# A change to a kernel

A Trainium2 kernel in Tile for eight cores. Each change is traced through the code before it is run; then its result is given, and at the end why.

## The inputs

From the reference program:

~~~python
kernel_name = 'mk_seq_preln_d1_jaxref_r4_bfd567'
~~~

The reference program's inputs, by name, type and shape, before any split over the cores:

~~~text
L0_attn_x: bfloat16 [2, 2048, 512]
L0_attn_CQ_w: bfloat16 [128, 512]
L0_attn_CQ_b: bfloat16 [128]
L0_attn_CQC_w: bfloat16 [0, 128]
L0_attn_CQC_b: bfloat16 [0]
L0_attn_CQR_w: bfloat16 [128, 512]
L0_attn_CQR_b: bfloat16 [128]
L0_attn_CKV_w: bfloat16 [128, 512]
L0_attn_CKV_b: bfloat16 [128]
L0_attn_CKR_w: bfloat16 [128, 512]
L0_attn_CKR_b: bfloat16 [128]
L0_attn_CKC_w: bfloat16 [0, 128]
L0_attn_CKC_b: bfloat16 [0]
L0_attn_CV_w: bfloat16 [128, 128]
L0_attn_CV_b: bfloat16 [128]
L0_attn_OUT_w: bfloat16 [512, 128]
L0_attn_OUT_b: bfloat16 [512]
L0_ffn_gate_w: bfloat16 [8, 512]
L0_ffn_w1: bfloat16 [8, 512, 352]
L0_ffn_w2: bfloat16 [8, 352, 512]
L0_ffn_w3: bfloat16 [8, 512, 352]
L0_ffn_sw1: bfloat16 [512, 352]
L0_ffn_sw2: bfloat16 [352, 512]
L0_ffn_sw3: bfloat16 [512, 352]
~~~

## The kernel

This version passes the check below. Parts that the changes do not touch are left out, as marked.

~~~python
import re
import numpy as np
from contextlib import ExitStack
import concourse.bass as bass
from concourse import mybir
from concourse.masks import make_identity
F = mybir.dt.float32
B = mybir.dt.bfloat16
E = mybir.EngineType
A = mybir.ActivationFunctionType
ALU = mybir.AluOpType
AX = mybir.AxisListType
GROUP = [list(range(8))]
H = 352
HP = 384
CAP = 64
I32 = mybir.dt.int32
SHIFT = 296.0
BOUND2 = 350464.0
NORM2 = 900.0
ORDER = """
3 4 11 46 12 5 15 13 18 14 16 7 21 19 17 9 24 22 20 6 28 25 23 29 31 32 35 36 26 27 V47 33 30 73 37 34 76 105
74 38 80 48 V39 77 81 75 83 53 78 86 8 79 84 43 82 89 10 54 85 55 87 93 50 90 161 96 94 97 91 88 92 100 V49
95 98 101 126 52 A51 102 99 57 129 58 103 V104 60 127 132 128 130 133 61 131 62 136 44 106 137 134 107 139
140 142 63 135 138 143 45 141 64 145 146 V65 108 149 66 150 147 220 67 241 152 68 242 144 243 148 156 69 153
110 151 182 157 111 154 113 70 183 185 155 158 159 188 186 A160 114 244 162 189 163 191 184 115 245 192 116
187 190 195 246 117 198 247 V118 196 199 193 119 201 249 164 194 197 204 120 202 71 A250 121 V248 208 205 72
200 166 122 251 203 209 167 A252 206 123 169 211 170 215 212 253 216 A254 291 213 207 292 210 217 214 171 218
269 172 173 293 V174 A219 A270 221 222 175 255 176 177 178 258 256 259 257 266 179 267 223 260 268 263 264
261 225 265 226 A262 297 228 124 A298 271 229 273 230 276 274 275 231 A272 281 277 232 282 125 278 A233 283
180 279 234 A280 235 236 284 285 286 294 295 237 181 296 287 319 238 V320 A288 301 V302 299 289 239 290 A300
240 303 391 341 392 A304 393 305 342 343 308 306 309 307 313 394 314 316 310 317 323 315 324 311 395 318 325
321 A312 369 326 396 A322 V370 327 331 332 397 334 328 333 335 347 399 349 A348 336 401 400 353 A350 450 V354
430 A451 403 V431 402 404 432 405 337 329 V433 A338 351 344 406 A330 345 407 V352 346 339 340 358 363 359 360
364 408 355 366 365 409 373 356 357 384 367 410 412 374 385 368 376 377 375 386 381 378 420 382 421 383 422
361 480 387 413 A362 A388 379 487 371 A380 428 A372 414 V429 423 426 424 V427 389 425 481 437 390 482 438 415
434 439 444 435 436 456 447 445 457 446 448 458 483 466 459 467 449 468 469 489 460 416 418 461 470 471 417
440 454 462 A441 A455 A463 419 484 452 491 A453 474 472 A475 464 V473 442 476 A465 V443 477 478 485 479 493
486
"""
def input_shard_spec():
    return {"L0_attn_x": ("core_a", ("core_b", "hbm"), None)}
def rope_tables():
    inv = 1.0 / 10000.0 ** (np.arange(0, 128, 2, dtype=np.float32) / np.float32(128))
    ang = np.arange(2048, dtype=np.float32)[None, :] * inv.astype(np.float32)[:, None]
    ang = np.concatenate([ang, ang], 0).astype(np.float64)
    sign = np.where(np.arange(128) < 64, -1.0, 1.0)[:, None]
    return np.stack([np.cos(ang), np.sin(ang) * sign], 1).astype(np.float32)
def kernel(tc, ins, outs):
    nc = tc.nc
    g = {k.replace("L0_attn_", "").replace("L0_ffn_", ""): v for k, v in ins.items()}
    out = outs[0]
    tab = nc.inline_tensor(rope_tables().reshape(128, 4096), name="rope_tab")
    aug = nc.inline_tensor(np.repeat(np.float32([[-SHIFT], [1.0]]), 2048, 1), name="aug_rows")
    pid = nc.gpsimd.partition_id()
    sh0 = (pid % 4) * 512
    SYNC = mybir.DependencyInfo(mybir.DependencyClass.Sync, mybir.DependencyReason.DATA)
    def after(later, earlier):
        tc.add_manual_dep(later.ins, earlier.ins.name, SYNC, reason="order")
    with ExitStack() as es:
        sb = es.enter_context(tc.sbuf_pool(name="sb", bufs=1))
        wk = es.enter_context(tc.sbuf_pool(name="wk", bufs=2))
        pS = es.enter_context(tc.psum_pool(name="pS", bufs=2))
        pA = es.enter_context(tc.psum_pool(name="pA", bufs=1))
        pH = es.enter_context(tc.psum_pool(name="pH", bufs=3))
        xs = sb.tile([128, 4, 512], B, name="xs")
        xv = g["x"][0].rearrange("(j p) d -> p j d", p=128)
        for j in (0, 2):
            nc.sync.dma_start(out=xs[:, j : j + 2, :], in_=xv[:, j : j + 2, :])
        wnat = sb.tile([128, 3, 512], B, name="wnat", tag="t_wnat")
        for i, n in enumerate(("CKR_w", "CQR_w", "CKV_w")):
            nc.sync.dma_start(out=wnat[:, i, :], in_=g[n][:, :])
        zer = sb.tile([128, 512], B, name="zer")
        nc.vector.memset(zer[:], 0.0)
        mhalf = sb.tile([128, 1], F, name="mhalf")
        nc.vector.memset(mhalf[:], -0.5)
        ones = sb.tile([1, 128], B, name="ones")
        nc.vector.memset(ones[:], 1.0)
        warm = sb.tile([128, 2], F, name="warm")
        nc.scalar.activation(warm[:, 0:1], mhalf[:], A.Gelu)
        ident = sb.tile([128, 128], B, name="ident")
        make_identity(nc, ident[:])
        cs = sb.tile([128, 2, 512], F, name="cs", tag="t_cs")
        nc.gpsimd.dma_start(out=cs[:], in_=tab[:, :].rearrange("p (t s) -> p t s", t=2)[:, :, bass.ds(sh0, 512)])
        rows = sb.tile([1, 1024], B, name="rows")
        for i, n in enumerate(("CKR_b", "CQR_b", "CKV_b", "CV_b")):
            nc.sync.dma_start(out=rows[:, 128 * i : 128 * i + 128], in_=g[n].rearrange("(o p) -> o p", o=1))
        cvn = sb.tile([128, 128], B, name="cvn")
        nc.sync.dma_start(out=cvn[:], in_=g["CV_w"][:, :])
        nc.sync.dma_start(out=rows[:, 512:1024], in_=g["OUT_b"].rearrange("(o p) -> o p", o=1))
        own = sb.tile([128, 4, 128], B, name="own")
        nc.sync.dma_start(out=own[:], in_=g["OUT_w"].rearrange("(k p) c -> p k c", p=128))
        gwn = sb.tile([8, 512], B, name="gwn")
        nc.sync.dma_start(out=gwn[:], in_=g["gate_w"][:, :])
        Va = sb.tile([128, 8, 4, 32], B, name="Va")
        QT = sb.tile([128, 8, 512], B, name="QT")
        KT = sb.tile([128, 8, 512], B, name="KT")
        nc.vector.memset(KT[:, 0:4], 0.0)
        nc.vector.memset(QT[:, 0:4], 0.0)
        def norm(src, dst):
            st = wk.tile([128, 6], F, name="st")
            mv = wk.tile([128, 2], F, name="mv")
            rs = wk.tile([128, 1], F, name="rs")
            nc.vector.bn_stats(st[:], src)
            nc.vector.bn_aggr(mv[:], st[:])
            nc.vector.tensor_scalar(rs[:], mv[:, 1:2], 1e-5, None, op0=ALU.add)
            p = nc.gpsimd.tensor_tensor(rs[:], rs[:], mhalf[:], op=ALU.pow)
            nc.vector.tensor_scalar(dst, src, mv[:, 0:1], rs[:], op0=ALU.subtract, op1=ALU.mult)
            return p
        def tr(n):
            return pH.tile([128, n, 128], B, name="tr", tag="h")
        dummy = pA.tile([128, 512], F, name="dummy", tag="acc")
        def keep_busy(n, rhs):
            for _ in range(n):
                nc.tensor.matmul(dummy[:], zer[:, 0:128], rhs, start=True, stop=True)
        keep_busy(10, zer[:])
        wT = sb.tile([128, 5, 4, 128], B, name="wT", tag="t_wT")
        for i in range(3):
            t = tr(4)
            for k in range(4):
                nc.tensor.transpose(t[:, k], wnat[:, i, k * 128 : (k + 1) * 128], ident[:])
            nc.scalar.copy(wT[:, i], t[:])
            if i < 2:
                nc.scalar.copy(wT[:, 3 + i, :, 0:64], t[:, :, 64:128])
                nc.scalar.copy(wT[:, 3 + i, :, 64:128], t[:, :, 0:64])
            keep_busy(2, wnat[:, i])
        xnT = sb.tile([128, 4, 512], B, name="xnT", tag="t_xnT")
        for j in range(4):
            xn = wk.tile([128, 512], B, name="xn")
            lastpow = norm(xs[:, j, :], xn[:])
            firstpow = lastpow if j == 0 else firstpow
            t = tr(4)
            for k in range(4):
                nc.tensor.transpose(t[:, k], xn[:, k * 128 : (k + 1) * 128], ident[:])
            last = (nc.vector.tensor_copy if j % 2 else nc.scalar.copy)(xnT[:, :, j * 128 : (j + 1) * 128], t[:])
            keep_busy(3, xn[:])
        for t, r, v in ((KT, 16, 1), (QT, 16, 0), (KT, 80, 1), (QT, 80, 0)):
            after(nc.gpsimd.dma_start(out=t[r : r + 1, 0:4], in_=aug[v : v + 1, :].rearrange("o (a f) -> o a f", f=512)), lastpow)
        bp = pH.tile([128, 5], F, name="bp", tag="h")
        for i in range(3):
            nc.tensor.matmul(bp[:, i : i + 1], rows[:, 128 * i : 128 * i + 128], ones[:, 0:1], start=True, stop=True)
        for i in range(2):
            nc.tensor.matmul(bp[0:64, 3 + i : 4 + i], rows[:, 128 * i + 64 : 128 * i + 128], ones[:, 0:1], start=True, stop=True)
            nc.tensor.matmul(bp[64:128, 3 + i : 4 + i], rows[:, 128 * i : 128 * i + 64], ones[:, 0:1], start=True, stop=True)
        bias = sb.tile([128, 5], F, name="bias")
        nc.scalar.copy(bias[:], bp[:])
        cvT = sb.tile([128, 128], B, name="cvT")
        t = tr(1)
        nc.tensor.transpose(t[:, 0], cvn[:], ident[:])
        nc.scalar.copy(cvT[:], t[:, 0])
        cvb = sb.tile([128, 128], F, name="cvb")
        t = pH.tile([128, 128], F, name="pcvb", tag="h")
        nc.tensor.matmul(t[:], ones[:], rows[:, 384:512], start=True, stop=True)
        nc.scalar.copy(cvb[:], t[:])
        def proj(pool, tag, i):
            p = pool.tile([128, 512], F, name="pp", tag=tag)
            for k in range(4):
                nc.tensor.matmul(p[:], wT[:, i, k], xnT[:, k], start=k == 0, stop=k == 3)
            return p
        hm = sb.tile([128, 8], B, name="hm")
        nc.gpsimd.memset(hm[:], 1.0)
        nc.gpsimd.affine_select(out=hm[:], in_=hm[:], pattern=[[-16, 8]], compare_op=ALU.is_ge, fill=0.0, base=0, channel_multiplier=1)
        nc.gpsimd.affine_select(out=hm[:], in_=hm[:], pattern=[[16, 8]], compare_op=ALU.is_ge, fill=0.0, base=15, channel_multiplier=-1)
        qk = sb.tile([128, 2, 512], B, name="qk")
        gelus = []
        ckv = sb.tile([128, 512], B, name="ckv")
        for i in range(2):
            pp = proj(pS, "s", i)
            tt = wk.tile([128, 2, 512], F, name="tt", tag="big")
            nc.vector.scalar_tensor_tensor(tt[:, 0], pp[:], bias[:, i : i + 1], cs[:, 0], op0=ALU.add, op1=ALU.mult)
            pp = proj(pH, "h", 3 + i)
            nc.vector.scalar_tensor_tensor(tt[:, 1], pp[:], bias[:, 3 + i : 4 + i], cs[:, 1], op0=ALU.add, op1=ALU.mult)
            nc.vector.tensor_tensor(tt[:, 0], tt[:, 0], tt[:, 1], op=ALU.add)
            gelus.append(nc.scalar.activation(qk[:, i], tt[:, 0], A.Gelu))
        p = proj(pS, "s", 2)
        gelus.append(nc.scalar.activation(ckv[:], p[:], A.Gelu, bias=bias[:, 2:3]))
        vs = sb.tile([128, 8, 4, 32], B, name="vs")
        nc.gpsimd.memset(vs[:, :, :, 16:32], 0.0)
        nc.gpsimd.memset(vs[:, :, :, 16:17], 1.0)
        pv = pH.tile([128, 4, 128], F, name="pv", tag="h")
        for j in range(4):
            nc.tensor.matmul(pv[:, j], ckv[:, j * 128 : (j + 1) * 128], cvT[:], start=True, stop=True)
        nc.vector.tensor_tensor(
            vs[:, :, :, 0:16], pv[:].rearrange("p j (s c) -> p s j c", c=16),
            cvb[:].rearrange("p (s o c) -> p s o c", s=8, o=1).to_broadcast([128, 8, 4, 16]), op=ALU.add)
        sq = sb.tile([128, 2, 512], B, name="sq")
        w = nc.scalar.activation(warm[:, 1:2], mhalf[:], A.Exp)
        for i in gelus:
            after(w, i)
        w1 = sb.tile([128, 9, 4, HP], B, name="w1")
        w3 = sb.tile([128, 9, 4, HP], B, name="w3")
        w2 = sb.tile([128, 9, 3, 512], B, name="w2")
        for w in (w1, w3):
            nc.gpsimd.memset(w[:, :, :, H:HP], 0.0)
        def load_weights(dep, *experts):
          for e in experts:
# ... lines 197 to 199 left out
            ds = [
                nc.sync.dma_start(out=w1[:, e, :, 0:H], in_=a.rearrange("(k p) h -> p k h", p=128)),
                nc.sync.dma_start(out=w3[:, e, :, 0:H], in_=c.rearrange("(k p) h -> p k h", p=128)),
                nc.sync.dma_start(out=w2[:, e, 0:2], in_=d[0:256].rearrange("(t p) d -> p t d", p=128)),
                nc.sync.dma_start(out=w2[0:96, e, 2], in_=d[256:352]),
            ]
            for i in ds:
                after(i, dep)
        load_weights(firstpow, 8, 0, 1)
        tri = sb.tile([128, 128], B, name="tri")
        nc.gpsimd.memset(tri[:], 1.0)
        nc.gpsimd.affine_select(out=tri[:], in_=tri[:], pattern=[[1, 128]], compare_op=ALU.is_gt, fill=0.0, base=0, channel_multiplier=-1)
        causal = sb.tile([128, 128], B, name="causal")
        nc.gpsimd.tensor_tensor(causal[:], tri[:], ident[:], op=ALU.add)
        slot = sb.tile([128, 128], F, name="slot")
        nc.gpsimd.iota(slot[:], pattern=[[1, 128]], base=-128, channel_multiplier=0, allow_small_or_imprecise_dtypes=True)
        slotb = sb.tile([128, 128], B, name="slotb")
        nc.gpsimd.tensor_copy(slotb[:], slot[:])
        owT = sb.tile([128, 4, 128], B, name="owT")
        gT = sb.tile([128, 4, 8], B, name="gT")
        ob = sb.tile([128, 512], B, name="ob")
        identf = sb.tile([128, 128], F, name="identf")
# ... lines 222 to 224 left out
        ao = sb.tile([128, 4, 8, 16], B, name="ao")
        mx = sb.tile([128, 3], F, name="mx")
        fl = sb.tile([1, 8], F, name="fl")
        ints = sb.tile([1, 8], I32, name="ints")
        flg = sb.tile([128, 3], F, name="flg")
        allf = sb.tile([128, 8, 3], F, name="allf")
        CORE = [E.PE, E.Activation, E.DVE, E.Pool]
        tail_mask = sb.tile([128, 128], F, name="tail_mask")
        nc.gpsimd.memset(tail_mask[:], 0.0)
        nc.gpsimd.affine_select(out=tail_mask[:], in_=tail_mask[:], pattern=[[-1, 128]], compare_op=ALU.is_ge, fill=-3e38, base=0, channel_multiplier=1)
        def true_max():
            m = wk.tile([128, 32, 32], B, name="rowmax", tag="big")
            nc.vector.memset(m[:], 0.0)
            keep = wk.tile([128, 1], F, name="keep")
# ... lines 239 to 241 left out
            for b in range(2):
                for qt in range(16):
                    c = 16 * b + qt
                    nk = (qt + 1) * 128
                    part = wk.tile([128, 6], F, name="part")
                    q = Qv[64 * b : 64 * b + 16, qt // 4, qt % 4, :]
                    for n, k0 in enumerate(range(0, nk, 512)):
                        w = min(512, nk - k0)
                        p = pS.tile([128, 2, 512], F, name="s", tag="s")
                        nc.tensor.matmul(p[:, 0, 0:w], q, KT[64 * b : 64 * b + 16, k0 // 512, 0:w], start=True, stop=True)
                        if k0 + w == nk:
                            d = wk.tile([128, 128], F, name="diag")
# ... lines 254 to 263 left out
            for i in range(4):
                t = pH.tile([128, 4, 128], B, name="mT", tag="h")
# ... lines 266 to 273 left out
            def __init__(self, eng, cost, fn, deps=(), acq=(), rel=(), prio=0.0, mode="f"):
                self.eng, self.cost, self.fn, self.mode, self.prio = eng, cost, fn, mode, prio
                self.deps = [d for d in deps if d is not None]
                self.acq, self.rel, self.end, self.slots = acq, rel, None, {}
                tasks.append(self)
        T = Task
        def copier(cost, dst, src, deps, acq=(), rel=(), prio=0.0):
            t = T("AV", cost, None, deps, acq, rel, prio)
            t.fn = lambda: (nc.vector.tensor_copy if t.eng == "V" else nc.scalar.copy)(dst(), src())
            return t
        def emit_in_order():
            for t in tasks:
                if t.fn:
                    t.fn()
            tasks.clear()
        def emit_scheduled():
            for e, n in re.findall(r"([AV]?)(\d+)", ORDER):
                t = tasks[int(n)]
                t.eng = e or t.eng
                if t.fn:
                    t.fn()
            tasks.clear()
        start_of, here, su = {}, {}, []
        oTs = [wk.tile([128, 2, 128], B, name="oT", bufs=4) for _ in range(4)]
        def attention(j):
            fill = bool(here)
            pr = 10 * j + 5
            d = {}
            lo = lambda kt: max(0, -(-(kt - j) // 4))
            groups, kt = [], 0
            while kt < 13 + j:
# ... lines 305 to 307 left out
            def unit(g, kts):
                i0 = lo(kts[0])
                na = 4 - i0
                n = len(kts)
                def S():
                    st = d["s", g] = pS.tile([128, 2, 512], F, name="s", tag="s")
                    sv = st[:, :, 0 : n * na * 128].rearrange("p b (n f) -> p b n f", n=n)
                    if fill and j < 1:
                        w = 256 if j == 0 else 256
                        for b in range(2):
                            nc.tensor.matmul(st[:, b, 0:w], zer[64 * b : 64 * b + 64, 0:128], zer[64 * b : 64 * b + 64, 0:w], start=True, stop=True)
                    for q, kt in enumerate(kts):
                        for b in range(2):
                            nc.tensor.matmul(
                                sv[:, b, q], Kv[64 * b : 64 * b + 64, kt // 4, kt % 4, :], Qv[64 * b : 64 * b + 64, i0:4, j, :], start=True, stop=True)
                def X():
                    pt = d["p", g] = wk.tile([128, 2, n, na, 128], B, name="pt", bufs=4)
                    nc.scalar.activation(pt[:].rearrange("p b n a f -> p b (n a f)"), d["s", g][:, :, 0 : n * na * 128], A.Exp, scale=0.25)
                def M(q):
                    pt = d["p", g]
                    if fill:
                        nc.vector.tensor_tensor(pt[:, :, q, 0], pt[:, :, q, 0], causal[:, None, :].to_broadcast([128, 2, 128]), op=ALU.mult)
                        return
                    nc.gpsimd.affine_select(
                        out=pt[:, :, q, 0], in_=pt[:, :, q, 0], pattern=[[0, 2], [1, 128]], compare_op=ALU.is_ge, fill=0.0, base=0, channel_multiplier=-1)
                def V():
                    if g == 0:
                        d["a"] = pA.tile([128, 2, 128], F, name="acc", tag="acc")
# ... lines 336 to 346 left out
                cols = n * na * 128
                ts = T("P", cols / 1950 + (0.18 if fill and j < 1 else 0.05), S, [d.get("S"), start_of.get("att")] + ([here["Q", j]] + [here["K", kt // 4] for kt in kts] if here else []), ["s", "pt"], prio=pr, mode="r")
                tx = T("A", 0.22 + cols * 2 * 0.00067, X, [ts], rel=[(ts, "s")], prio=pr)
                ms = [T("V" if fill else "G", 0.25, (lambda q=q: M(q)), [tx], prio=pr) for q, kt in enumerate(kts) if kt >= j and (kt - j) % 4 == 0]
                tv = T("P", n * (0.14 if na > 2 else 0.07) + 0.05, V, [tx, d.get("V"), here.get("V")] + ms, ["a"] if g == 0 else [], rel=[(ts, "pt")], prio=pr, mode="c")
                d["S"], d["V"] = ts, tv
# ... lines 353 to 355 left out
            for g, kts in enumerate(groups):
                unit(g, kts)
            start_of["att"] = d["S"]
            return copier((0.38, 0.36), lambda: oTs[j][:], lambda: d["a"][:], [d["V"]], rel=[(d["T"], "a")], prio=pr)
        Ar = sb.tile([128, 4, 8, 16], B, name="Ar")
        x1 = sb.tile([128, 4, 512], F, name="x1")
        xh = sb.tile([128, 4, 512], B, name="xh", tag="t_cs")
        xhT = sb.tile([128, 4, 4, 128], B, name="xhT", tag="t_wT")
        sel = sb.tile([128, 4, 8, CAP], B, name="sel", tag="t_xnT")
        swT = sb.tile([128, 4, 4, 128], B, name="swT", tag="t_wnat")
        res = sb.tile([128, 4, 512], B, name="res")
        allr = sb.tile([128, 2, 8, 512], B, name="allr")
        tps = sb.tile([128, 4, 8, 1], B, name="tps")
        cbs = sb.tile([128, 4, 8, 1], B, name="cbs")
        ov = sb.tile([128, 4, 8], F, name="ov")
        base = sb.tile([128, 5, 8], F, name="base")
        nc.gpsimd.memset(base[:, 0], 0.0)
        hot = sb.tile([128, 8], F, name="hot")
        hs_ = sb.tile([128, 4], F, name="hs_")
        flh = sb.tile([1, 8], F, name="flh")
        names = sb.tile([1, 8], F, name="names")
        nc.gpsimd.iota(names[:], pattern=[[1, 8]], base=0, channel_multiplier=0, allow_small_or_imprecise_dtypes=True)
        onesq = sb.tile([128, 128], B, name="onesq")
        nc.gpsimd.memset(onesq[:], 1.0)
        def setup(dep):
            d = {}
            def P1():
                d["o"] = pH.tile([128, 4, 128], B, name="tr", tag="h")
                for k in range(4):
                    nc.tensor.transpose(d["o"][:, k], own[:, k], ident[:])
            def P2():
                d["g"] = pH.tile([128, 4, 8], B, name="tg", tag="h")
                for k in range(4):
                    nc.tensor.transpose(d["g"][:, k], gwn[:, k * 128 : (k + 1) * 128], ident[0:8, 0:8])
            def P3():
                d["b"] = pH.tile([128, 512], F, name="pob", tag="h")
                nc.tensor.matmul(d["b"][:], ones[:], rows[:, 512:1024], start=True, stop=True)
            r = []
            for fn, k, dst, c, m in ((P3, "b", ob, 0.6, "f"), (P1, "o", owT, 0.33, "f"), (P2, "g", gT, 0.1, "f")):
                p = T("P", 0.27, fn, [dep], ["h"], prio=70, mode=m)
                r.append(copier((c, c), (lambda dst=dst: dst[:]), (lambda k=k: d[k][:]), [p], rel=[(p, "h")], prio=70))
            return r
        def norms(dep):
            d = {}
            def P():
                nb = d["nb"] = pH.tile([128, 2, 8, 4], F, name="nb", tag="h")
                for i in range(2):
                    for j in range(4):
                        nc.tensor.matmul(nb[:, i, :, j], sq[:, i, j * 128 : j * 128 + 128], hm[:], start=True, stop=True)
            a = T("G", 2.2, lambda: nc.gpsimd.tensor_tensor(sq[:], qk[:], qk[:], op=ALU.mult), [dep], prio=90)
            p = T("P", 0.25, P, [a], ["h"], prio=90)
            return T("V", 0.25, lambda: nc.vector.tensor_reduce(flg[:, 0:2], d["nb"][:].rearrange("p i s j -> p i (s j)"), axis=AX.X, op=ALU.max), [p], rel=[(p, "h")], prio=90)
        def verdict(dep):
            d = {}
            def P():
                d["t"] = pH.tile([1, 3, 128], F, name="mt", tag="h")
                for i in range(3):
                    nc.tensor.transpose(d["t"][:, i], mx[:, i : i + 1], identf[:])
            def V1():
                nc.vector.tensor_reduce(fl[:, 0:3], d["t"][:], axis=AX.X, op=ALU.max)
            def V2():
                nc.vector.tensor_tensor(fl[:, 3:4], fl[:, 0:1], fl[:, 1:2], op=ALU.mult)
                nc.vector.tensor_scalar(fl[:, 4:6], fl[:, 0:2], NORM2, None, op0=ALU.is_gt)
            def V3():
                nc.vector.scalar_tensor_tensor(fl[:, 3:4], fl[:, 3:4], BOUND2, fl[:, 2:3], op0=ALU.is_gt, op1=ALU.max)
            def V4():
                nc.vector.tensor_reduce(fl[:, 0:1], fl[:, 3:6], axis=AX.X, op=ALU.max)
            t = T("V", 0.2, lambda: nc.vector.tensor_reduce(mx[:], allf[:].rearrange("p r f -> p f r"), axis=AX.X, op=ALU.max), [dep], prio=230)
            p = T("P", 0.5, P, [t], ["h"], prio=230)
            v = T("V", 0.2, V1, [p], rel=[(p, "h")], prio=230)
            for fn in (V2, V3, V4, lambda: nc.vector.tensor_copy(ints[:, 0:1], fl[:, 0:1])):
                v = T("V", 0.15, fn, [v], prio=230)
            return v
        def post(j, at_done, base_done=None, fresh=True):
            pr = 10 * j + 6
            d = {}
            def P1():
                d["o"] = pH.tile([128, 2, 2, 2, 32], B, name="ot", tag="h")
                for i in range(2):
                    nc.tensor.transpose(d["o"][:, i].rearrange("p b r c -> p (b r c)"), oTs[j][:, i], ident[:])
            def V1():
                o = d["o"]
                rd = wk.tile([128, 2, 2, 2, 1], F, name="rd")
                nc.vector.reciprocal(rd[:], o[:, :, :, :, 16:17])
                for b in range(2):
                    nc.vector.tensor_tensor(
                        ao[:, j, 4 * b : 4 * b + 4].rearrange("p (h r) c -> p h r c", h=2), o[:, :, b, :, 0:16],
                        rd[:, :, b].to_broadcast([128, 2, 2, 16]), op=ALU.mult)
            def G1():
                with tc.collective(replica_groups=GROUP, shared_outs=[Ar[:, j]], sems=1) as cc:
                    n = cc.remote_dma_broadcast_einops(Ar[:, j], ao[:, j], remote_sem=cc.sems[0], rearrange="R P S F -> S P R F")
                    cc.wait_inc(cc.sems[0], n, acquire=[Ar[:, j]])
            def P2():
                d["t"] = pH.tile([128, 1, 128], B, name="tr", tag="h")
                nc.tensor.transpose(d["t"][:, 0], Ar[:, j].rearrange("p r c -> p (r c)"), ident[:])
            def V2():
                d["at"] = wk.tile([128, 128], B, name="at")
                i = nc.vector.tensor_copy(d["at"][:], d["t"][:, 0])
                if fresh:
                    load_weights(i, *{0: (5, 6), 1: (7,)}.get(j, ()))
            def P3():
                d["p"] = pH.tile([128, 512], F, name="o", tag="h")
                nc.tensor.matmul(d["p"][:], d["at"][:], owT[:].rearrange("p k c -> p (k c)"), start=True, stop=True)
            def V3():
                nc.vector.tensor_add(x1[:, j], d["p"][:], x1[:, j])
                st = wk.tile([128, 6], F, name="st")
                mv = d["mv"] = wk.tile([128, 2], F, name="mv")
                rs = d["rs"] = wk.tile([128, 1], F, name="rs")
                nc.vector.bn_stats(st[:], x1[:, j])
                nc.vector.bn_aggr(mv[:], st[:])
                nc.vector.tensor_scalar(rs[:], mv[:, 1:2], 1e-5, None, op0=ALU.add)
            def G3():
                nc.gpsimd.tensor_tensor(d["rs"][:], d["rs"][:], mhalf[:], op=ALU.pow)
            def V4():
                nc.vector.tensor_scalar(xh[:, j], x1[:, j], d["mv"][:, 0:1], d["rs"][:], op0=ALU.subtract, op1=ALU.mult)
            def P4():
                d["t4"] = pH.tile([128, 4, 128], B, name="tr", tag="h")
                for k in range(4):
                    nc.tensor.transpose(d["t4"][:, k], xh[:, j, k * 128 : (k + 1) * 128], ident[:])
            def P5():
                d["lg"] = pH.tile([128, 8], F, name="lg", tag="h")
                for k in range(4):
                    nc.tensor.matmul(d["lg"][:], xhT[:, j, k], gT[:, k], start=k == 0, stop=k == 3)
            def A5():
                d["sg"] = wk.tile([128, 8], F, name="sg")
                nc.scalar.activation(d["sg"][:], d["lg"][:], A.Tanh, scale=0.5)
            def V5():
                l = wk.tile([128, 8], F, name="l")
                m8 = wk.tile([128, 8], F, name="m8")
                d["ms"] = wk.tile([128, 8], B, name="ms")
                nc.vector.tensor_copy(l[:], d["lg"][:])
                nc.vector.max(m8[:], l[:])
                nc.vector.tensor_scalar(d["ms"][:], l[:], m8[:, 1:2], None, op0=ALU.is_ge)
            def P6():
                d["ps"] = pH.tile([128, 2, 8], F, name="ps", tag="h")
                nc.tensor.matmul(d["ps"][:, 0], tri[:], d["ms"][:], start=True, stop=True)
                nc.tensor.matmul(d["ps"][:, 1], onesq[:], d["ms"][:], start=True, stop=True)
            def V6():
                tp = tps[:, j]
                nc.vector.scalar_tensor_tensor(tp[:, :, 0], d["ms"][:], -128.0, d["ps"][:, 0], op0=ALU.mult, op1=ALU.add)
                nc.vector.tensor_scalar(ov[:, j], d["ps"][:, 1], -float(CAP), 0.0, op0=ALU.add, op1=ALU.max)
                nc.vector.tensor_tensor(
                    sel[:, j], slotb[:, None, 0:CAP].to_broadcast([128, 8, CAP]), tp.to_broadcast([128, 8, CAP]), op=ALU.is_equal)
            def V7():
                sg = d["sg"]
                dn = wk.tile([128, 1], F, name="dn")
                nc.vector.scalar_tensor_tensor(sg[:], sg[:], 1.0, d["ms"][:], op0=ALU.add, op1=ALU.mult)
                nc.vector.tensor_reduce(dn[:], sg[:], axis=AX.X, op=ALU.add)
                nc.vector.tensor_scalar(dn[:], dn[:], 2e-20, 0.8, op0=ALU.add, op1=ALU.mult)
                nc.vector.reciprocal(dn[:], dn[:])
                nc.vector.tensor_scalar(cbs[:, j, :, 0], sg[:], dn[:], None, op0=ALU.mult)
            def G7():
                d["sw"] = wk.tile([128, 8, CAP], B, name="sw")
                nc.gpsimd.tensor_tensor(d["sw"][:], sel[:, j], cbs[:, j].to_broadcast([128, 8, CAP]), op=ALU.mult)
                nc.gpsimd.tensor_tensor(base[:, j + 1], base[:, j], ov[:, j], op=ALU.add)
# ... lines 511 to 521 left out
            p4 = T("P", 0.22, P4, [v4], ["h"], prio=pr)
            v4b = copier((0.48, 0.33), lambda: xhT[:, j], lambda: d["t4"][:], [p4], rel=[(p4, "h")], prio=pr)
            p5 = T("P", 0.1, P5, [v4b], ["h"], prio=pr)
            a5 = T("A", 0.06, A5, [p5], prio=pr)
# ... lines 526 to 533 left out
        def routed(j, d, selv, y_extra, out, pr, wready=None, spare=False, deps=(), before=()):
            pool, tag, hk = (pS, "s", "s") if spare else (pH, "h", "h")
            r = {}
            def xc():
                if "xc" not in r:
                    r["xc"] = allr[:, 0, 0:4].rearrange("p k (e s) -> p k e s", e=8) if spare else wk.tile([128, 4, 8, CAP], B, name="xc", tag="big")
                return r["xc"]
            def ybt():
                if "yb" not in r:
                    r["yb"] = allr[:, 0, 4:8] if spare else wk.tile([128, 4, 512], B, name="yb", bufs=1)
                return r["yb"]
# ... lines 545 to 547 left out
            def gather(k):
                def P():
                    r["gp", k] = pool.tile([128, 8, CAP], F, name="gp", tag=tag)
                    nc.tensor.matmul(r["gp", k][:].rearrange("p e s -> p (e s)"), xh[:, j, k * 128 : (k + 1) * 128], selv().rearrange("p e s -> p (e s)"), start=True, stop=True)
                p = T("P", 0.27, P, [d["sel"]] + list(deps), [hk] + (["xc"] if k == 0 else []), prio=pr)
                c = copier((0.48, 0.6), lambda: xc()[:, k], lambda: r["gp", k][:], [p], rel=[(p, hk)], prio=pr)
                return p, c
            for k in range(4):
# ... lines 556 to 558 left out
            def hidden(e):
                def P():
                    hu = r["hu", e] = pool.tile([128, 2, 3, CAP], F, name="hs", tag=tag)
                    for v, w in enumerate((w1, w3)):
                        for ht in range(3):
                            for k in range(4):
                                nc.tensor.matmul(hu[:, v, ht], w[:, e, k, ht * 128 : ht * 128 + 128], xc()[:, k, e], start=k == 0, stop=k == 3)
                def A1():
                    r["th", e] = allr[:, 1, 1, 0 : 3 * CAP].rearrange("p (t s) -> p t s", t=3) if spare else wk.tile([128, 3, CAP], B, name="ths", bufs=3)
                    nc.scalar.activation(r["th", e][:], r["hu", e][:, 0], A.Tanh, scale=0.5)
                def V1():
                    hu = r["hu", e]
                    gg = r["g", e] = allr[:, 1, 2 + e % 4, 0 : 3 * CAP].rearrange("p (t s) -> p t s", t=3) if spare else wk.tile([128, 3, CAP], B, name="gs", bufs=8)
                    nc.vector.scalar_tensor_tensor(gg[:], r["th", e][:], 1.0, hu[:, 0], op0=ALU.add, op1=ALU.mult)
                    nc.vector.tensor_tensor(gg[:], gg[:], hu[:, 1], op=ALU.mult)
# ... lines 574 to 578 left out
            for c in range(4):
                pair = [hidden(2 * c), hidden(2 * c + 1)]
                if c == 1:
                    def PT():
                        r["t"] = pool.tile([128, 4, 128], B, name="tr", tag=tag)
                        for k in range(4):
                            nc.tensor.transpose(r["t"][:, k], d["sw"][:, 2 * k : 2 * k + 2].rearrange("p e s -> p (e s)"), ident[:])
                    pt_ = T("P", 0.26, PT, [d["swd"]], [hk], prio=pr)
                    ct = copier((0.48, 0.33), lambda: sT, lambda: r["t"][:], [pt_], rel=[(pt_, hk)] + ([(d["swd"], "sw")] if d["swd"].slots is not None and "sw" in d["swd"].acq else []), prio=pr)
                def down(lo, w, c=c, pair=pair):
                    def P():
                        ys = r["ys", c, lo] = pool.tile([128, w], F, name="ys", tag=tag)
                        for ht in range(3):
                            sz = 96 if ht == 2 else 128
                            for q in range(2):
                                nc.tensor.matmul(ys[64 * q : 64 * q + 64], r["g", 2 * c + q][0:sz, ht], w2[0:sz, 2 * c + q, ht, lo : lo + w], start=ht == 0, stop=ht == 2)
                    p = T("P", 0.8 * w / 512, P, [pair[0][1], pair[1][1]], [hk] + (["yb"] if c == 0 and lo == 0 and not spare else []),
                          rel=[] if spare or lo + w < 512 else [(pair[0][0], "gs"), (pair[1][0], "gs")], prio=pr + (lo > 0), mode="c")
                    return p, copier((0.27 + 0.21 * (w // 512), 0.33 + 0.27 * (w // 512)), lambda: ybt()[:, c, lo : lo + w], lambda: r["ys", c, lo][:], [p], rel=[(p, hk)], prio=pr)
                for n in range(parts):
                    p, cp = down(n * 512 // parts, 512 // parts)
# ... lines 600 to 602 left out
            def PY(lo, w):
                y = r["y", lo] = pool.tile([128, w], F, name="y", tag=tag)
                ex = y_extra()
                for n, (gg, q, ht) in enumerate(ex):
                    sz = 96 if ht == 2 else 128
                    nc.tensor.matmul(y[:], gg[0:sz, q], w2[0:sz, 8, ht, lo : lo + w], start=n == 0, stop=False)
                for c in range(4):
                    nc.tensor.matmul(y[:], sT[:, c], ybt()[:, c, lo : lo + w], start=c == 0 and not ex, stop=c == 3)
            extra_rel = d.get("gg_rel", []) if not spare else []
            ends, last = [], None
            for n in range(parts):
                w = 512 // parts
                py = last = T("P", 0.27 * (4 if spare else 7) / parts, (lambda lo=n * w: PY(lo, w)), outs_[n] + [ct, last] + (d.get("shared", []) if not spare else []) + list(before), [hk],
                              rel=([] if spare else [(firsty, "yb"), (first, "xc")]) + extra_rel if n == parts - 1 else [], prio=pr)
                ends.append(T("V", 0.62 / parts + (0.05 if parts > 1 else 0), (lambda lo=n * w: out(r["y", lo], lo, w)), [py], rel=[(py, hk)], prio=pr))
            return ends
        def moe(j, d, final, wready=None, before=()):
# ... lines 620 to 622 left out
            def half(hts):
                m = len(hts)
                r = {}
                def P():
                    hu = r["hu"] = pH.tile([128, 2, 2, 128], F, name="hu", tag="h")
                    for q, ht in enumerate(hts):
                        for v, w in enumerate((w1, w3)):
                            for k in range(4):
                                nc.tensor.matmul(hu[:, v, q], w[:, 8, k, ht * 128 : ht * 128 + 128], xhT[:, j, k], start=k == 0, stop=k == 3)
                def A1():
                    r["th"] = wk.tile([128, 2, 128], B, name="th", bufs=3)
                    nc.scalar.activation(r["th"][:, 0:m], r["hu"][:, 0, 0:m], A.Tanh, scale=0.5)
                def V1():
                    hu, th = r["hu"], r["th"]
                    gg = wk.tile([128, 2, 128], B, name="gg", bufs=4)
                    nc.vector.scalar_tensor_tensor(gg[:, 0:m], th[:, 0:m], 1.0, hu[:, 0, 0:m], op0=ALU.add, op1=ALU.mult)
                    nc.vector.scalar_tensor_tensor(gg[:, 0:m], gg[:, 0:m], 0.5, hu[:, 1, 0:m], op0=ALU.mult, op1=ALU.mult)
                    for q, ht in enumerate(hts):
                        sh.append((gg, q, ht))
# ... lines 642 to 647 left out
            half((2,))
            return routed(j, d, lambda: sel[:, j], lambda: sh, lambda y, lo, w: final(j, y, lo, w), pr, wready, before=before)
        def spill(pd, norms_done):
            pr = 112
            r = {}
            g7 = pd[3]["swd"]
            u = wk.tile([128, 2, 4, 8], F, name="u8")
            v = wk.tile([128, 2, 4, 1], F, name="v8")
            hb = hot[:, None, :].to_broadcast([128, 4, 8])
            def V1():
                nc.vector.tensor_reduce(hs_[:, 0:1], base[:, 4], axis=AX.X, op=ALU.max)
                nc.vector.tensor_reduce(hs_[:, 1:2], base[:, 4], axis=AX.X, op=ALU.add)
            def V2():
                nc.vector.tensor_scalar(hot[:], base[:, 4], hs_[:, 0:1], None, op0=ALU.is_ge)
                nc.vector.tensor_scalar(hs_[:, 2:3], hs_[:, 1:2], hs_[:, 0:1], None, op0=ALU.is_gt)
                nc.vector.scalar_tensor_tensor(u[:, 0], tps[:, :, :, 0], -float(CAP), base[:, 0:4], op0=ALU.is_ge, op1=ALU.mult)
            def V4():
                nc.vector.scalar_tensor_tensor(hs_[:, 3:4], hs_[:, 0:1], 0.0, flg[:, 2:3], op0=ALU.is_gt, op1=ALU.is_gt)
            def G4():
                nc.gpsimd.tensor_tensor(hot[:], hot[:], hs_[:, 3:4].to_broadcast([128, 8]), op=ALU.mult)
                nc.gpsimd.tensor_tensor(flh[:], hot[0:1], names[:], op=ALU.mult)
                nc.gpsimd.tensor_tensor(u[:, 0], u[:, 0], tps[:, :, :, 0], op=ALU.add)
                nc.gpsimd.tensor_tensor(u[:, 0], u[:, 0], hb, op=ALU.mult)
                nc.gpsimd.tensor_tensor(u[:, 1], cbs[:, :, :, 0], hb, op=ALU.mult)
            def V5():
                nc.vector.tensor_reduce(hs_[0:1, 3:4], flh[:], axis=AX.X, op=ALU.add)
                nc.vector.tensor_reduce(v[:, :, :, 0], u[:], axis=AX.X, op=ALU.add)
                nc.vector.tensor_copy(ints[:, 2:3], hs_[0:1, 3:4])
                s2 = r["s2"] = wk.tile([128, 2, 4, CAP], B, name="s2", tag="pt", bufs=4)
                nc.vector.tensor_tensor(
                    s2[:, 0], slotb[:, None, 128 - CAP : 128].to_broadcast([128, 4, CAP]), v[:, 0].to_broadcast([128, 4, CAP]), op=ALU.is_equal)
            def G5():
                s2 = r["s2"]
                nc.gpsimd.tensor_tensor(s2[:, 1], s2[:, 0], v[:, 1].to_broadcast([128, 4, CAP]), op=ALU.mult)
                with tc.collective(replica_groups=GROUP, shared_outs=[allf[:]], sems=1) as cc:
                    n = cc.remote_dma_broadcast_einops(allf[:], flg[:], remote_sem=cc.sems[0], repeat="R p f -> S p R f")
                    cc.wait_inc(cc.sems[0], n, acquire=[allf[:]])
            def P6():
                r["e"] = nc.values_load(ints[0:1, 2:3], engines=[E.PE], min_val=0, max_val=7)
                gp = r["gp"] = pS.tile([128, 4, CAP], F, name="gp2", tag="s")
                for k in range(4):
                    for j in range(4):
                        nc.tensor.matmul(gp[:, k], xh[:, j, k * 128 : (k + 1) * 128], r["s2"][:, 0, j], start=j == 0, stop=j == 3)
            def V6():
                r["x2"] = wk.tile([128, 4, CAP], B, name="x2", tag="pt", bufs=4)
                nc.vector.tensor_copy(r["x2"][:], r["gp"][:])
            def P7():
                r["t2"] = pS.tile([CAP, 4, 128], B, name="t2", tag="s")
                for j in range(4):
                    nc.tensor.transpose(r["t2"][:, j], r["s2"][:, 1, j], ident[:])
            def A7():
                r["sT"] = wk.tile([CAP, 4, 128], B, name="sT", tag="pt", bufs=4)
                nc.scalar.copy(r["sT"][:], r["t2"][:])
            def P8(q):
                if q == 0:
                    r["hu"] = pS.tile([128, 2, 512], F, name="hu2", tag="s")
                for k in range(4):
                    nc.tensor.matmul(r["hu"][0:CAP, q, 0:H], r["x2"][:, k], (w1, w3)[q][:, bass.ds(r["e"], 1), k, 0:H].rearrange("p o h -> p (o h)"), start=k == 0, stop=k == 3)
            def A8():
                r["g2"] = wk.tile([CAP, 2, 512], B, name="g2", tag="pt", bufs=4)
                nc.scalar.activation(r["g2"][:, 1, 0:H], r["hu"][0:CAP, 0, 0:H], A.Tanh, scale=0.5)
            def V8():
                g2, hu = r["g2"], r["hu"]
                nc.vector.scalar_tensor_tensor(g2[:, 0, 0:H], g2[:, 1, 0:H], 1.0, hu[0:CAP, 0, 0:H], op0=ALU.add, op1=ALU.mult)
                nc.vector.tensor_tensor(g2[:, 0, 0:H], g2[:, 0, 0:H], hu[0:CAP, 1, 0:H], op=ALU.mult)
            def P9():
                r["t3"] = pS.tile([128, 3, CAP], B, name="t3", tag="s")
                for ht in range(3):
                    sz = 96 if ht == 2 else 128
                    nc.tensor.transpose(r["t3"][0:sz, ht], r["g2"][:, 0, ht * 128 : ht * 128 + sz], ident[0:CAP, 0:CAP])
            def A9():
                r["gT2"] = wk.tile([128, 3, CAP], B, name="gT2", tag="pt", bufs=4)
                nc.scalar.copy(r["gT2"][:, 0:2], r["t3"][:, 0:2])
                nc.scalar.copy(r["gT2"][0:96, 2], r["t3"][0:96, 2])
            def P10():
                r["y2"] = pS.tile([128, 512], F, name="y2", tag="s")
                for ht in range(3):
                    sz = 96 if ht == 2 else 128
                    nc.tensor.matmul(r["y2"][0:CAP], r["gT2"][0:sz, ht], w2[0:sz, bass.ds(r["e"], 1), ht].rearrange("p o d -> p (o d)"), start=ht == 0, stop=ht == 2)
            def A10():
                r["yb"] = wk.tile([CAP, 512], B, name="yb2", tag="pt", bufs=4)
                nc.scalar.copy(r["yb"][:], r["y2"][0:CAP])
            def P11(j):
                r["o", j] = pS.tile([128, 512], F, name="y3", tag="s")
                nc.tensor.matmul(r["o", j][:], r["sT"][:, j], r["yb"][:], start=True, stop=True)
            v1 = T("V", 0.15, V1, [g7], prio=pr)
            v2 = T("V", 0.45, V2, [v1], prio=pr)
            v3 = T("V", 0.1, lambda: nc.vector.scalar_tensor_tensor(flg[:, 2:3], hs_[:, 0:1], float(CAP), hs_[:, 2:3], op0=ALU.is_gt, op1=ALU.max), [v2], prio=pr)
            v4 = T("V", 0.1, V4, [v3], prio=pr)
            g4 = T("G", 1.0, G4, [v4], prio=pr)
            v5 = T("V", 0.75, V5, [g4, start_of["att"]], ["pt"], prio=pr)
            g5 = T("G", 1.0, G5, [v5, norms_done], prio=pr)
            w = T(None, 2.0, None, [v5])
            p6 = T("P", 0.6, P6, [w, start_of["att"]], ["s"], prio=pr)
            v6 = T("V", 0.35, V6, [p6], ["pt"], rel=[(p6, "s")], prio=pr)
            p7 = T("P", 0.37, P7, [g5, p6], ["s"], prio=pr)
            a7 = T("A", 0.48, A7, [p7], ["pt"], rel=[(p7, "s"), (v5, "pt")], prio=pr)
            p8 = T("P", 0.72, lambda: P8(0), [v6], ["s"], prio=pr)
            a8 = T("A", 0.4, A8, [p8], ["pt"], prio=pr)
            p8b = T("P", 0.72, lambda: P8(1), [p8], rel=[(v6, "pt")], prio=pr)
            v8 = T("V", 1.0, V8, [a8, p8b], rel=[(p8, "s")], prio=pr)
            p9 = T("P", 0.15, P9, [v8], ["s"], rel=[(a8, "pt")], prio=pr)
            a9 = T("A", 0.27, A9, [p9], ["pt"], rel=[(p9, "s")], prio=pr)
            p10 = T("P", 0.8, P10, [a9], ["s"], rel=[(a9, "pt")], prio=pr)
            a10 = T("A", 0.48, A10, [p10], ["pt"], rel=[(p10, "s")], prio=pr)
            r["g5"] = T(None, 3.0, None, [g5])
            done, last = [], a10
            for j in range(4):
                last = T("P", 0.27, (lambda j=j: P11(j)), [a10, a7, last], ["s"], prio=pr)
                done.append(T("V", 0.62, (lambda j=j: final(j, r["o", j])), [last, pd[j]["v7"]], rel=[(last, "s")], prio=pr))
            return done, r["g5"]
        adds = {}
        def final(j, y, lo=0, w=512):
            adds[j] = adds.get(j, 0) + w
            nc.vector.tensor_add((res if adds[j] > 512 else x1)[:, j, lo : lo + w], y[:], x1[:, j, lo : lo + w])
        def send(j, store, parts=1):
            w = 512 // parts
            dst = [allr[:, j % 2, :, n * w : n * w + w] for n in range(parts)]
            with tc.collective(replica_groups=GROUP, shared_outs=dst, sems=parts) as cc:
                inc = [
                    cc.remote_dma_broadcast_einops(dst[n], res[:, j, n * w : n * w + w], remote_sem=cc.sems[n], repeat="R p f -> S p R f")
                    for n in range(parts)]
                for n in range(parts):
                    cc.wait_inc(cc.sems[n], inc[n], acquire=[dst[n]])
            for n in range(parts):
                store.dma_start(
                    out=out.rearrange("b (i j p) d -> j p (b i) d", j=4, p=128)[j, :, :, n * w : n * w + w], in_=dst[n])
        def base_row(j):
            nc.vector.tensor_tensor(x1[:, j], xs[:, j], ob[:], op=ALU.add)
        keep_busy(6, zer[:])
        with tc.manual_schedule(engines={E.PE, E.Activation, E.DVE, E.Pool, E.SP}):
            with tc.collective(replica_groups=GROUP, shared_outs=[QT[0:16], KT[0:16], Va[:]], sems=3) as cc:
                i0 = cc.remote_dma_broadcast_einops(KT[0:16], qk[:, 0], remote_sem=cc.sems[0], rearrange="R (S p) f -> S p R f")
                i1 = cc.remote_dma_broadcast_einops(QT[0:16], qk[:, 1], remote_sem=cc.sems[1], rearrange="R (S p) f -> S p R f")
                i2 = cc.remote_dma_broadcast_einops(
                    Va[:].rearrange("p r j c -> p r (j c)"), vs[:].rearrange("p s j c -> p s (j c)"),
                    remote_sem=cc.sems[2], rearrange="R P S F -> S P R F")
                cc.wait_inc(cc.sems[0], i0, acquire=[KT[0:16]])
                cc.wait_inc(cc.sems[1], i1, acquire=[QT[0:16]])
                cc.wait_inc(cc.sems[2], i2, acquire=[Va[:]])
            arr = {k: T(None, t, None) for k, t in (("K", 0.0), ("Q", 1.8), ("V", 2.8))}
            here["V"] = arr["V"]
            def spread(x, i):
                def fn():
                    a, b = (KT[64:80, i], KT[0:16, 4 + i]) if x == "K" else (Qv[64:80, 0:4, i, :], Qv[0:16, 4:8, i, :])
                    c = nc.vector.tensor_copy(a, b)
                    if (x, i) == ("Q", 0):
                        load_weights(c, 2, 3, 4)
                here[x, i] = T("V", 0.25, fn, [arr[x]], prio=-1 if i == 0 else 1 + i)
            for i in range(4):
                spread("K", i)
                spread("Q", i)
            pd, wready, fin = {}, {}, {}
            for j in range(4):
                done = attention(j)
                if j == 0:
                    wready.update({e: T(None, 13.0 if e < 4 else 17.0, None) for e in (2, 3, 4)})
                    norms_done = norms(arr["V"])
                if j == 0:
                    su[:] = setup(start_of["first"])
                b = T("V", 0.6, (lambda j=j: base_row(j)), [su[0]], prio=80 + j)
                pd[j] = post(j, done, b)
                wready.update({e: pd[j]["w"] for e in {0: (5, 6), 1: (7,)}.get(j, ())})
            for j in range(4):
                if j == 3:
                    sp, gathered = spill(pd, norms_done)
                fin[j] = moe(j, pd[j], final, wready, [sp[3]] if j == 3 else ())
            verdict(gathered)
            here.clear()
            prev = None
            for j in range(4):
                gs_ = T("G", 0.8, (lambda j=j: send(j, nc.sync, len(fin[j]))), fin[j] + [sp[j], prev, start_of["att"]], prio=200)
                prev = T(None, 3.2, None, [gs_])
            emit_scheduled()
            rare = nc.values_load(ints[0:1, 0:1], engines=CORE + [E.SP], min_val=0, max_val=1)
            with tc.If(rare > 0):
                true_max()
                adds.clear()
                su.clear()
                for j in range(4):
                    base_row(j)
                    d = post(j, attention(j), fresh=False)
                    moe(j, d, final)
                    emit_in_order()
                    s2 = wk.tile([128, 8, CAP], B, name="sel2", tag="pt", bufs=4)
                    sw2 = wk.tile([128, 8, CAP], B, name="sw2", tag="pt", bufs=4)
                    nc.vector.tensor_tensor(
                        s2[:], slotb[:, None, CAP : 2 * CAP].to_broadcast([128, 8, CAP]), tps[:, j].to_broadcast([128, 8, CAP]), op=ALU.is_equal)
                    nc.vector.tensor_tensor(sw2[:], s2[:], cbs[:, j].to_broadcast([128, 8, CAP]), op=ALU.mult)
                    z = T(None, 0.0, None)
                    routed(j, {"sel": z, "swd": z, "sw": sw2}, lambda: s2[:], lambda: [], lambda y, lo, w: final(j, y, lo, w), 0, spare=True)
                    emit_in_order()
                    send(j, nc.scalar)
~~~

## The check

Each version is built for the chip and then run in the instruction-level simulator with its race detector on. The run must end, and the outputs must be finite and agree with the reference within bounds. A version can fail by a data race, a semaphore race, a deadlock, NaN or inf, wrong values, a read of memory that it has not written, or a refusal by the build. The simulator fills memory that was never written with NaN and refuses most reads of bytes that still belong to an earlier tile. Tile gives a tile its slot at its first write; tiles of one tag take their slots in the order in which the code first writes them, while other ready work may be reordered; a deadlock over slots is found when the kernel is built.

## Change 1, to the kernel above

~~~diff
--- before.py
+++ after.py
@@ -19,24 +19,23 @@
 BOUND2 = 350464.0
 NORM2 = 900.0
 ORDER = """
-3 4 11 46 12 5 15 13 18 14 16 7 21 19 17 9 24 22 20 6 28 25 23 29 31 32 35 36 26 27 V47 33 30 73 37 34 76 105
-74 38 80 48 V39 77 81 75 83 53 78 86 8 79 84 43 82 89 10 54 85 55 87 93 50 90 161 96 94 97 91 88 92 100 V49
-95 98 101 126 52 A51 102 99 57 129 58 103 V104 60 127 132 128 130 133 61 131 62 136 44 106 137 134 107 139
-140 142 63 135 138 143 45 141 64 145 146 V65 108 149 66 150 147 220 67 241 152 68 242 144 243 148 156 69 153
-110 151 182 157 111 154 113 70 183 185 155 158 159 188 186 A160 114 244 162 189 163 191 184 115 245 192 116
-187 190 195 246 117 198 247 V118 196 199 193 119 201 249 164 194 197 204 120 202 71 A250 121 V248 208 205 72
-200 166 122 251 203 209 167 A252 206 123 169 211 170 215 212 253 216 A254 291 213 207 292 210 217 214 171 218
-269 172 173 293 V174 A219 A270 221 222 175 255 176 177 178 258 256 259 257 266 179 267 223 260 268 263 264
-261 225 265 226 A262 297 228 124 A298 271 229 273 230 276 274 275 231 A272 281 277 232 282 125 278 A233 283
-180 279 234 A280 235 236 284 285 286 294 295 237 181 296 287 319 238 V320 A288 301 V302 299 289 239 290 A300
-240 303 391 341 392 A304 393 305 342 343 308 306 309 307 313 394 314 316 310 317 323 315 324 311 395 318 325
-321 A312 369 326 396 A322 V370 327 331 332 397 334 328 333 335 347 399 349 A348 336 401 400 353 A350 450 V354
-430 A451 403 V431 402 404 432 405 337 329 V433 A338 351 344 406 A330 345 407 V352 346 339 340 358 363 359 360
-364 408 355 366 365 409 373 356 357 384 367 410 412 374 385 368 376 377 375 386 381 378 420 382 421 383 422
-361 480 387 413 A362 A388 379 487 371 A380 428 A372 414 V429 423 426 424 V427 389 425 481 437 390 482 438 415
-434 439 444 435 436 456 447 445 457 446 448 458 483 466 459 467 449 468 469 489 460 416 418 461 470 471 417
-440 454 462 A441 A455 A463 419 484 452 491 A453 474 472 A475 464 V473 442 476 A465 V443 477 478 485 479 493
-486
+3 7 4 11 15 46 12 16 5 48 18 19 13 V47 14 21 17 24 20 22 28 23 25 6 52 31 V49 9 29 26 35 32 27 30 33 36 73 43
+34 74 37 76 38 10 V39 77 161 80 44 75 78 81 83 53 84 86 54 87 45 79 82 89 93 85 55 88 90 91 96 94 220 8 97 50
+98 100 92 95 101 126 99 102 V51 127 57 129 58 103 V104 60 132 130 106 128 136 133 139 61 134 62 131 135 137
+140 142 107 143 138 141 63 64 V65 145 149 66 146 147 241 105 152 150 67 108 144 242 148 68 156 110 243 153 69
+154 151 182 157 111 113 183 185 70 155 158 159 247 114 186 A160 188 191 162 244 189 184 163 V248 187 115 192
+164 190 116 195 198 117 245 193 196 249 194 246 199 V118 201 197 200 71 119 202 120 204 208 203 72 V250 166
+121 167 122 269 169 205 209 211 A270 212 123 170 215 206 216 251 213 291 253 171 207 217 210 A252 172 214 292
+293 218 173 A254 A219 221 V174 222 175 176 177 258 259 255 256 223 178 260 257 266 263 179 267 268 261 264
+265 225 353 A262 226 228 A354 124 229 271 273 A272 276 274 230 277 351 275 231 A352 278 281 232 282 A233 283
+279 234 235 125 180 236 284 A280 297 285 A298 294 286 237 295 287 296 238 319 V320 239 A288 299 303 289 A304
+A300 181 301 240 290 341 391 A302 305 308 342 392 393 343 306 309 307 310 316 313 394 317 323 318 311 314 324
+395 315 325 321 A312 331 A322 334 326 396 332 397 333 347 335 327 399 336 349 328 V350 401 400 A348 430 329
+V431 337 402 A330 428 A338 344 369 345 V429 403 373 346 404 432 374 V370 405 375 A433 406 376 358 407 377 339
+378 359 360 450 363 408 A451 340 364 409 410 426 355 A427 356 412 365 366 357 414 413 384 367 416 487 368 385
+386 480 420 421 381 382 422 361 371 A362 383 A372 387 379 481 A380 V388 417 482 423 424 389 434 435 425 415
+444 390 436 437 445 459 446 438 460 439 469 461 466 470 489 471 467 456 457 447 418 448 491 468 458 449 440
+A441 442 452 462 V443 483 484 A453 474 485 472 V463 A475 A473 486 419 454 464 A455 A465 476 477 478 479 494
 """
 def input_shard_spec():
     return {"L0_attn_x": ("core_a", ("core_b", "hbm"), None)}
@@ -816,8 +815,9 @@
             here.clear()
             prev = None
             for j in range(4):
-                gs_ = T("G", 0.8, (lambda j=j: send(j, nc.sync, len(fin[j]))), fin[j] + [sp[j], prev, start_of["att"]], prio=200)
-                prev = T(None, 3.2, None, [gs_])
+                ready = [fin[j][-1], T(None, 1.3, None, [fin[j][0]])] if j == 3 else fin[j]
+                gs_ = T("G", 0.8, (lambda j=j: send(j, nc.sync, 2)), ready + [sp[j], prev, start_of["att"]], prio=200)
+                prev = T(None, 5.5, None, [gs_]) if j < 3 else None
             emit_scheduled()
             rare = nc.values_load(ints[0:1, 0:1], engines=CORE + [E.SP], min_val=0, max_val=1)
             with tc.If(rare > 0):
~~~

### Trace

Step 1. Hunk 1 replaces ORDER, so it alters emission order, some A/V engine choices, and the first-write order of tags h (3 slots), big and gs. Hunk 2 makes all four sends use two parts: two semaphores and two column halves of `allr[:, j % 2]` each. It adds a task without a function for j = 3 and drops the last `prev`. The costs 1.3 and 5.5 only describe time.

Step 2. Do the numbers in ORDER still name the right tasks? Arrivals are 0–2 and spreads 3–10. Attention(0) is 11–39: kt 0, 1, 2, 3, 4, (5,6), (7,8) and (9..12) give 8 units with 4 masks, 28 tasks and a copier. The three placeholders are 40–42, norms 43–45, setup 46–51, base 52, post(0) 53–72. The remaining attentions end at 104, 160 and 219. The moe calls begin at 241, 291, 341 and 420, and spill is 391–419 (29 tasks, 398 and 411 without functions). Verdict is 480–486. Moe(3) has 6+8+24+2+16+4 = 60 tasks, 420–479, so it has two parts and `fin[3]` is [477, 479]. The sends were 487, 489, 491, 493. Now the 1.3 placeholder is 493 and the last send 494. The new ORDER has 494 and not 493, which matches. The numbers sampled in each block are all present.

Step 3. Are reads emitted before their writers in the early part? It begins `3 7 4 11 15`. Unit 15 is kt 1, which reads K block 0 (task 3) and Q0 (task 4). K1 (5) comes before 24 (kt 4), K2 (7) before 31, K3 (9) before 35, and Q1 (6) before 73. `ob` (47) comes before base 52, `owT` (49) before 60 and `gT` (51) before 66.

Step 4. Do s and pt slots suffice? Scores 11 and 15 fill s; 18 follows exp 12, 21 follows 16, 24 follows 19, 28 follows 22, 31 follows 25, 35 follows 29, 73 follows 32. For pt, exp 25 is the fifth and follows V task 14; 29 follows 17, 32 follows 20, 36 follows 23. In spill, 399 and 401 hold s until 400 and 402; 403 lives to 406 beside 407 alone, and 416 follows 413. No wait points to a later instruction.

Step 5. Do the three h slots suffice? First allocations run 66, 241, 110, 69, 113, 247, 162, 244, 117, 249. Evacuations are 68, 243, 111, 70, 114, V248, 163, 246, V118, V250. Each allocation finds the one three earlier already evacuated: 69 after 68, 113 after 243, 247 after 111, 162 after 70, 244 after 114, 117 after V248. A middle trip: 175 after A254, 258 after V174, 178 after 177, 263 after 257, 261 after 179, 353 after 265. The tail: 466, 456 and 447 are three at once, freed by 468, 458 and 449 before 440; then 442, 452, 462 with V443 and A453 before 474 and 472. Verdict's 481 joins 379 and 387, after A372. Occupancy stays at three or below.

Step 6. Tag big has two slots, and `xc` is created by the first gather copier to run. Here `353 ... A354` (moe 2, k = 3) precedes `297 285 A298` (moe 1). The first-write order is therefore moe 0 (V248), moe 2 (A354), moe 1 (A298), moe 3 (V431). Moe 0's last reader of xc is the hidden matmul 284, emitted before 297, so A298 finds that slot releasable.

Step 7. V431 needs a third reuse while moe 2's xc is live until 384, which comes much later. Moe 1's readers end with 331 and 334, both before V431. Slots come from a free pool, so moe 1's slot serves. If slots were instead handed out strictly in rotation, V431 would want moe 2's, and VectorE would block ahead of work that 384 needs: a deadlock. The described free-pool allocation closes that, although this is the tightest place. The gather at 353 itself has its data: xh from 172 and sel from 179 precede it.

Step 8. Other tags. `yb` has one slot: A312 follows 289, A362 follows 339, A441 follows 389. `sw`: 181 follows PT 269 and 240 follows PT 319. `gg`: 343 follows 289, 422 follows 339. `sg` and `ms`: 176 follows 71, 235 follows 124. G7 writes base in the order 72, 125, 181, 240. Nothing blocks.

Step 9. Does `final` still put the completed sum in `res`? For j = 0, 290 writes x1 and 413 writes res. For j = 1, 340 precedes 415. For j = 2, 417 comes first, then 390 reaches 1024 and writes res. For j = 3 an interleaving of half 477 before 419 would lose columns, but the tail is `419 454 464 A455 A465 476 477 478 479`. Thus `adds` goes 512 (x1), 768 (res), 1024 (res). Send 487 follows 413, 489 follows 340 and 415, 491 follows 417 and 390, and 494 follows 479. All of `res` is written before each send.

Step 10. Two-part sends. With w = 256, `dst` has columns 0:256 and 256:512; `res[:, j, n * w : n * w + w]` matches, and the store's `out` slice uses the same columns. Each `inc[n]` has its own `cc.sems[n]`, and `cc.wait_inc(..., acquire=[dst[n]])` precedes the store. So two broadcasts do not share one count, the hazard for which the Trainium skill's DMA page asks one semaphore per in-flight transfer. The passing j = 3 send had this two-part form already.

Step 11. Could send 2 overwrite `allr[:, 0]` while send 0's store reads it? Both name the region in `shared_outs`, and the store is a tracked read of `dst[n]`, so the collective's entry orders against it; dropping `prev` for j = 3 removes no instruction. In the rare branch, `send(j, nc.scalar)` spans both halves of tracked bytes. The sends ask for three more semaphores in all, small against the 256 on the core, of which some are reserved.

Step 12. The verdict's 486 now precedes the last send, but `values_load(ints[0:1, 0:1])` still follows emission. Its chain 480–486 is in order, after G5 (397) fills allf and norms (45) fills `flg[:, 0:2]`. Spill's 401 follows 397, and 399 follows 396, which writes `ints[:, 2:3]`.

Step 13. Hidden lines of routed and moe may add dependencies, but these cannot change the emission order. No fault is found. The riskiest new access is the early A354, moe 2's `xc` ahead of moe 1's; 284 before 297 and 334 before V431, with free-pool slots, close it. The forecast is a pass, with a slot deadlock as the main alternative.

Verdict before the run: it passes the check (chance of passing: 73 in 100).

### Result

The version passed the check.

## Why change 1 passed

A near version deadlocked:

~~~text
concourse.bass_interp.DeadlockException: Deadlock detected!
Tile xc_1353 (needed by I-1354, InstTensorCopy from kernel.py::282) is waiting for a slot of tag 'big' of pool 'wk' (bufs=2); all of that tag's slots are held by xc_1082, xc_947.
Tile hs_1397 (needed by I-1398, InstMatmult from kernel.py::565) is waiting for a slot of tag 'h' of pool 'pH' (bufs=3); all of that tag's slots are held by gp_1349, hs_1364, ys_1357.
If the tiles on a line above must be live at the same time, raise bufs= for their tag or give some of them another tag.
[cut]
~~~

From that version to this one:

~~~diff
--- before.py
+++ after.py
@@ -20,22 +20,21 @@
 NORM2 = 900.0
 ORDER = """
-9 3 4 5 11 46 12 15 13 16 18 21 14 19 17 22 24 28 20 7 25 V47 23 26 31 29 6 32 105 27 33 35 220 73 36 74 30
-34 76 37 38 80 77 52 V39 50 53 78 54 83 75 55 43 V51 79 81 8 86 82 84 89 87 93 85 90 91 161 88 96 92 94 95
-100 48 97 57 126 58 101 98 60 V49 129 99 102 103 61 127 132 130 A104 44 136 128 133 106 137 62 131 63 134 139
-140 64 142 135 138 141 107 10 45 143 V65 145 149 146 108 66 241 147 67 150 152 242 144 68 148 156 69 110 151
-153 182 243 154 111 70 157 113 158 114 183 185 186 155 247 159 188 191 A160 162 115 V248 249 189 184 187 163
-192 195 A250 190 116 196 71 117 V118 244 193 198 245 119 164 253 201 246 72 194 197 120 121 199 V254 251 202
-122 204 208 166 123 167 A252 205 200 203 209 301 A302 124 169 211 215 170 171 212 216 269 206 213 291 303 207
-217 210 172 292 A270 A304 293 214 218 A219 173 221 V174 222 175 223 258 176 177 259 260 255 256 178 257 179
-263 264 266 261 265 267 268 A262 225 351 226 A352 228 271 273 229 230 276 274 A272 275 277 281 231 278 282
-284 232 285 283 A233 286 279 234 235 A280 180 287 125 236 319 A288 181 237 294 A320 295 238 299 239 A300 289
-296 297 341 A298 290 240 305 342 391 392 308 306 393 343 394 307 309 313 316 310 323 314 317 315 324 311 395
-318 326 A312 325 327 331 334 332 396 328 335 321 333 329 336 397 337 A322 V330 349 V338 A350 347 399 400 V348
-344 369 345 403 A370 404 480 353 405 346 406 A354 401 339 355 340 356 357 363 358 402 364 366 407 359 408 365
-367 360 373 374 376 368 375 377 378 409 428 410 381 382 V429 384 383 412 385 413 420 421 386 361 379 422 V362
-371 V380 487 387 432 414 A388 V372 426 A427 481 V433 450 416 415 423 482 489 V451 430 424 A431 389 425 444
-417 483 390 445 446 434 435 437 438 447 448 436 456 439 484 466 449 469 457 467 485 458 459 418 468 470 440
-491 471 460 452 A441 461 462 A453 474 A463 A475 419 464 472 V465 442 454 A473 V455 V443 476 477 478 486 479
-494
+3 7 4 11 15 46 12 16 5 48 18 19 13 V47 14 21 17 24 20 22 28 23 25 6 52 31 V49 9 29 26 35 32 27 30 33 36 73 43
+34 74 37 76 38 10 V39 77 161 80 44 75 78 81 83 53 84 86 54 87 45 79 82 89 93 85 55 88 90 91 96 94 220 8 97 50
+98 100 92 95 101 126 99 102 V51 127 57 129 58 103 V104 60 132 130 106 128 136 133 139 61 134 62 131 135 137
+140 142 107 143 138 141 63 64 V65 145 149 66 146 147 241 105 152 150 67 108 144 242 148 68 156 110 243 153 69
+154 151 182 157 111 113 183 185 70 155 158 159 247 114 186 A160 188 191 162 244 189 184 163 V248 187 115 192
+164 190 116 195 198 117 245 193 196 249 194 246 199 V118 201 197 200 71 119 202 120 204 208 203 72 V250 166
+121 167 122 269 169 205 209 211 A270 212 123 170 215 206 216 251 213 291 253 171 207 217 210 A252 172 214 292
+293 218 173 A254 A219 221 V174 222 175 176 177 258 259 255 256 223 178 260 257 266 263 179 267 268 261 264
+265 225 353 A262 226 228 A354 124 229 271 273 A272 276 274 230 277 351 275 231 A352 278 281 232 282 A233 283
+279 234 235 125 180 236 284 A280 297 285 A298 294 286 237 295 287 296 238 319 V320 239 A288 299 303 289 A304
+A300 181 301 240 290 341 391 A302 305 308 342 392 393 343 306 309 307 310 316 313 394 317 323 318 311 314 324
+395 315 325 321 A312 331 A322 334 326 396 332 397 333 347 335 327 399 336 349 328 V350 401 400 A348 430 329
+V431 337 402 A330 428 A338 344 369 345 V429 403 373 346 404 432 374 V370 405 375 A433 406 376 358 407 377 339
+378 359 360 450 363 408 A451 340 364 409 410 426 355 A427 356 412 365 366 357 414 413 384 367 416 487 368 385
+386 480 420 421 381 382 422 361 371 A362 383 A372 387 379 481 A380 V388 417 482 423 424 389 434 435 425 415
+444 390 436 437 445 459 446 438 460 439 469 461 466 470 489 471 467 456 457 447 418 448 491 468 458 449 440
+A441 442 452 462 V443 483 484 A453 474 485 472 V463 A475 A473 486 419 454 464 A455 A465 476 477 478 479 494
 """
 def input_shard_spec():
~~~

Tag `big` has two slots, and moe calls 0 to 3 each need one for `xc`, held from the first gather copy to the last hidden matmul. Tile's rule, in the check's text and the message: a first write waits until a slot is released.

Here the first writes are V248 (moe 0), A354 (moe 2), A298 (moe 1) and V431 (moe 3). `284 A280 297 285 A298` puts moe 0's last reader, 284, ahead of A298; 331, 334 and, last, 326 end moe 1's use before V431. Every claim finds a free slot.

The near version writes `301 A302`, opening moe 1's `xc` early, then `225 351 226 A352 228 271 273 229 230 276`. A352 opens a third `xc` while moe 0 still needs 273, 276, 281 and 284. By the order of the ids, xc_947 and xc_1082 are those of moe 0 and 1, xc_1353 is A352's, gp_1349 is 351, ys_1357 is 271, hs_1364 is 273 and hs_1397 is 276. The six ids between ys_1357 and hs_1364 fit one down step's 3 × 2 matmuls.

276 then lacks an `h` slot: gp_1349 waits for A352's copy, and the others cannot be freed without the copy A272 and the tanh 274 (which 275 needs), and both stand behind A352 on ScalarE. A352 waits for moe 0's readers, 276 among them, so the cycle closes.

On a chip. No chip run of this version is shown, and a pass in the simulator leaves that open.

The trace in hindsight. The forecast was right. Steps 6 and 7 decided it: they list the first writes of `xc` and the readers that free each slot (step 7 with the slips named below), the place where the near version broke.

Step 5 is false in "First allocations run 66": the first `h` tile in ORDER is 46, followed by 48, 44, 53, 50 and others before 66. The ten numbers themselves come in that order. Step 4 is false in "403 lives to 406 beside 407 alone": 407 comes after 406, when 403's tile is finished, so the two never overlap. Step 7 is false in its last readers: in ORDER, 326 follows 334 and is the last reader of moe 1's tile, and 381 follows 384 and is the last reader of moe 2's; 326 still comes before V431, so the conclusion holds.

Step 2's task numbers and step 13 rest partly on left-out lines, and step 11's ordering at the collective's entry is a guess. The pass settles the slot doubt of step 7, which is decided when the kernel is built, and, for the simulator only, the send doubt of step 11.

To carry over. When a hand-written emission order changes, list the first writes of each tag in that order and check that the last reader of the tile to be evicted is emitted before each reuse. Include readers that need a slot of another tag held by the waiting copy.
